# A change to a kernel

A Trainium2 kernel in raw Bass. Each change is traced through the code before it is run; then its result is given, and at the end why.

## The inputs

From the reference program:

~~~python
kernel_name = 'mk_audio_tower_d1_tok_audfeat512_r4_236433'
~~~

The reference program's inputs, by name, type and shape:

~~~text
x: float32 [16, 64, 750]
L0_tok_w1: float32 [202, 808]
L0_tok_b1: float32 [808]
L0_tok_w2: float32 [808, 128]
L0_tok_b2: float32 [128]
L0_attn_W_qkv: float32 [128, 1536]
L0_attn_W_out: float32 [512, 128]
L0_attn_b_out: float32 [128]
L0_ffn_Wr: float32 [128, 8]
L0_ffn_W1: float32 [8, 128, 512]
L0_ffn_b1: float32 [8, 512]
L0_ffn_W2: float32 [8, 512, 128]
L0_ffn_b2: float32 [8, 128]
~~~

## The kernel

This version passes the check below. Parts that the changes do not touch are left out, as marked.

~~~python
import math
from contextlib import ExitStack
import numpy as np
import concourse.bass as bass
from concourse import mybir
ds = bass.ds
class Tally:
    def __init__(self, sem):
        self.sem, self.base, self.k = sem, 0, 0
    def up(self, n=1):
        self.k += n
        return self.base + self.k
    def now(self):
        return self.base + self.k
    def enter(self, i, start, per):
        self.start, self.per, self.outer = start, per, self.base + self.k
        self.base, self.k = self.outer + (i - start) * per, 0
    def leave(self, trips):
        assert self.k == self.per, (self.k, self.per)
        self.base, self.k = self.outer + trips * self.per, 0
class Counts:
    def __init__(self, sems):
        self.t = {n: Tally(s) for n, s in sems.items()}
    def up(self, name, n=1):
        return self.t[name].up(n)
    def job(self, s):
        return s, self.t[f"slot{s}"].up()
    def enter(self, i, start, per):
        self.loop = per
        for n, k in per.items():
            self.t[n].enter(i, start, k)
    def leave(self, trips):
        for n in self.loop:
            self.t[n].leave(trips)
PLAN = [("score", 4), ("turn", 0), ("out", 1), ("turn", 1), ("relu", 2), ("score", 5), ("mix", 0),
# ... lines 36 to 41 left out
NO_JOB = ("mix", "relu", "relu next", "columns", "real imaginary", "magnitudes", "half phases",
          "every hidden")
BEFORE = ("hid", "emb", "col1", "qk", "v", "next", "relu next")
AFTER = (("out", 1), ("col2", 0), ("logit", 0))
FIRST = [("first", 0), ("first", 3), ("first", 2), ("first", 1), ("magnitudes", 2), ("emb", 0)]
START = [("columns", 3), ("half phases", 1), ("col1", 0), ("real imaginary", 3), ("qk", 0),
# ... lines 48 to 50 left out
END = [("out", 1), ("every hidden", 0), ("col2", 0), ("logit", 0)]
STEPS = [("residual", 1), ("second norm", 0), ("largest", 2), ("thresholds", 2), ("largest", 3), ("settle", 2),
         ("thresholds", 3), ("largest", 0), ("settle", 3), ("thresholds", 0),
         ("largest", 1), ("settle", 0), ("thresholds", 1), ("residual", 0), ("settle", 1), ("first norm", 0)]
STEPS_BEFORE = tuple((s, d) for s in ("largest", "thresholds", "settle") for d in (0, 1))
STEPS_AFTER = (("residual", 1), "second norm")
def steps(skip=()):
    return [(step, n) for step, n in STEPS
            if not (skip and (AFTER[0] in skip and (step in STEPS_AFTER or (step, n) in STEPS_AFTER)
                              or "next" in skip and (step, n) in STEPS_BEFORE
                              or "emb" in skip and step == "first norm"))]
# ... lines 62 to 75 left out
def per_round(rounds):
    n = {f"slot{s}": 0 for s in range(4)}
    at = 0
    for kind, k in PLAN:
        if kind not in NO_JOB:
            n[f"slot{at % 3}"] += rounds
            at += 1
        elif kind == "mix" and k % 4 == 0:
            n["slot3"] += rounds
    return n
def audio_tower(nc, x, tok_w1, tok_b1, tok_w2, tok_b2, w_qkv, w_out, b_out, w_r, e_w1, e_b1, e_w2, e_b2,
                cos_c, sin_c, out):
    f32, bf16, i32 = mybir.dt.float32, mybir.dt.bfloat16, mybir.dt.int32
    ALU, ACT, AX = mybir.AluOpType, mybir.ActivationFunctionType, mybir.AxisListType
    RMAX, RADD = bass.bass_isa.ReduceOp.max, bass.bass_isa.ReduceOp.add
    P = 128
    B, CH, T = x.shape
    PATCH = 200
    S = -(-T // PATCH)
    BINS = PATCH // 2 + 1
    HALF = PATCH // 2
    HID = tok_w1.shape[1]
    D = tok_w2.shape[1]
    MT = HID // P
    MR = HID - MT * P
    DH = 64
    HALVES = ((0, MR), (DH, DH + MR))
    ROWS = B * CH
    PARTS = ROWS * S // 1024
    NTOK = ROWS * S
    NT = NTOK // P
    G = NTOK // 512
    SEQ = NTOK // B
    HEADS = 8
    INNER = HEADS * DH
    E = w_r.shape[1]
    F = e_w1.shape[2]
    GE = E - 1
    CAP = min(1024, NTOK)
    CT = CAP // P
    EPS = 1e-5
    TINY = 1e-36
    SIGN, PI_BITS = -2147483648, 0x40490FDB
    LOWEST = -3.0e38
    rows2 = nc.dram_tensor("rows2", (NTOK, D), f32, kind="Internal").ap()
    plane = [nc.dram_tensor(f"plane{e}", (NTOK, D), f32, kind="Internal").ap() for e in range(GE)]
    ctx = ExitStack()
    with ctx:
        def sb(name, shape, dt=f32):
            return ctx.enter_context(nc.sbuf_tensor(name, shape, dt))
# ... lines 126 to 190 left out
        NS = 8
# ... lines 192 to 226 left out
        JB = 8
        BITS = 30
# ... lines 229 to 232 left out
        pr = cut([P, E, NT])
        seg32 = cut([P, E, NT])
        sel = cut([P, E, NT], bf16)
# ... lines 236 to 263 left out
        NZ = 2
        z = [cut([P, NT, D]) for i in range(NZ)]
        every_y = z[1]
        every_w = cut([P, NT])
# ... lines 268 to 288 left out
        ps = [ctx.enter_context(nc.psum_tensor(f"ps{i}", [P, 1024], f32)) for i in range(4)]
# ... lines 290 to 303 left out
        sems = {n: None if n.startswith("slot") and n[4:].isdigit() else ctx.enter_context(nc.semaphore(n))
                for n in names}
        block = ctx.enter_context(nc.Block())
        def layernorm(v, c, tiles, to, between):
# ... lines 308 to 313 left out
            v.drain()
            v.tensor_scalar(var_eps[:, :], mv[:, :, 1], EPS, None, ALU.add).then_inc(sems["ve_ok"], 1)
            between()
            v.wait_ge(sems["rstd_ok"], c.up("rstd_ok"))
# ... lines 318 to 322 left out
        def _(sp):
# ... lines 324 to 327 left out
            def part_in(i):
                sp.wait_ge(sems["fold_used"], i + 1)
                sp.dma_start(x_cur[:, :, 0:T], xr[i * (2 * P):(i + 1) * (2 * P), :].rearrange("(t p) n -> p t n", p=P))\
                    .then_inc(sems["x_in"], 16)
# ... lines 332 to 360 left out
            def rows_out(t):
                sp.wait_ge(sems["xn2_ok"], c.up("xn2_ok"))
                sp.dma_start(rows2[ds(t * 512, 512), :].rearrange("(j p) d -> p j d", p=P),
                             xn2[:, :, :]).then_inc(sems["rows_out"], 16)
# ... lines 365 to 376 left out
            def weights_in(e):
                p = e % 2
                sp.wait_ge(sems["ew_used"], e + 1)
                sp.dma_start(ew1[p][:, :], e_w1[e, :, :]).then_inc(sems[f"ew_in{p}"], 16)
                sp.dma_start(ew2[p][:, :, :], e_w2[e, :, :].rearrange("(k f) d -> f k d", f=P))\
                    .then_inc(sems[f"ew_in{p}"], 16)
                sp.dma_start(eb1[p][:, :], e_b1[e, :].rearrange("(k f) -> f k", f=P),
                             allow_slow_non_contiguous=True).then_inc(sems[f"ew_in{p}"], 16)
                sp.dma_start(eb2[p][:, :], e_b2[e, :].partition_broadcast(P)).then_inc(sems[f"ew_in{p}"], 16)
            def scattered(e):
                sp.wait_ge(sems[f"y_out{e % 2}"], (e // 2 + 1) * (16 * CT))
            for e in range(2):
                weights_in(e)
            for e in range(2, GE):
                weights_in(e)
            for e in range(GE - 2, GE):
                scattered(e)
                if e < GE - 1:
                    sp.dma_start(z[0][:, :, :], plane[e].rearrange("(p j) d -> p j d", p=P)).then_inc(sems["z_in0"], 16)
            last = plane[GE - 1].rearrange("(p j) d -> p j d", p=P)
            for q in range(4):
                rows = slice(q * NT // 4, (q + 1) * NT // 4)
# ... lines 399 to 405 left out
        def _(g):
# ... lines 407 to 424 left out
            g.engine_nop().then_inc(sems["const"], 1)
            def power():
                g.wait_ge(sems["ve_ok"], c.up("ve_ok"))
                g.tensor_tensor(rstd[:, :], var_eps[:, :], minus_half[:, :], ALU.pow)\
                    .then_inc(sems["rstd_ok"], 1)
            def anymore(d):
                g.wait_ge(sems["more_ok"], c.up("more_ok"))
                g.sem_inc(sems["pool_held"], 1)
                g.tensor_reduce(more_all[0:1, d, :], more[:, d, :], AX.C, ALU.max)\
                    .then_inc(sems["anymore_ok"], 1)
            def attention_round(skip=()):
                for step, n in steps(skip):
                    if step in ("first norm", "second norm"):
                        power()
                    elif step == "thresholds":
                        anymore(n)
            power()
            anymore(0)
            anymore(1)
            power()
            attention_round(AFTER)
            with g.Fori(0, G // 2 - 2) as r:
                c.enter(r, 0, {"ve_ok": 4, "more_ok": 8})
                for _ in range(2):
                    attention_round()
                c.leave(G // 2 - 2)
            attention_round()
            attention_round(("hid", "emb"))
            attention_round(BEFORE)
            power()
            g.wait_ge(sems["every_w_in"], 64)
            left = vb2
            for n in range(3):
                g.tensor_copy(vb2_part[n][:, :], left[:, :])
                g.drain()
                if n < 2:
                    g.tensor_tensor(vb2_left[:, :], left[:, :], vb2_part[n][:, :], ALU.subtract)
                    left = vb2_left
                    g.drain()
            g.tensor_tensor(vb2_sum[:, :], vb2_part[0][:, :], ident[0:3, 0:1].to_broadcast([3, D]), ALU.mult)
            for n in range(1, 3):
                g.tensor_tensor(vb2_part[n][:, :], vb2_part[n][:, :], ident[0:3, n:n + 1].to_broadcast([3, D]), ALU.mult)
                g.drain()
                g.tensor_tensor(vb2_sum[:, :], vb2_sum[:, :], vb2_part[n][:, :], ALU.add)
                g.drain()
            g.memset(vb2_one[:, :], 1.0)
            g.drain()
            g.engine_nop().then_inc(sems["b2_ok"], 1)
            g.wait_ge(sems["mx_in"], 1)
            g.partition_all_reduce(all_max[:, :], lg_max[:, :], P, RMAX).then_inc(sems["mx_ok"], 1)
            g.wait_ge(sems["sm_in"], 1)
            g.partition_all_reduce(all_sum[:, :], ex_sum[:, :], P, RADD).then_inc(sems["sm_ok"], 1)
            g.wait_ge(sems["ex_ok"], 1)
            g.tensor_copy(vals[:, :, :, 0], iota_r[:, 0:NT].unsqueeze(1).to_broadcast([P, E, NT]))
            g.tensor_copy(vals[:, :, :, 1], iota_p[:, :].unsqueeze(1).to_broadcast([P, E, NT]))
            g.wait_ge(sems["round_ok"], 1)
            g.tensor_tensor(rest[:, :, :], pr[:, :, :], vals[:, :, :, 2], ALU.subtract).then_inc(sems["rest_ok"], 1)
            g.wait_ge(sems["round_ok"], 2)
            g.tensor_tensor(vals[:, :, :, 4], rest[:, :, :], vals[:, :, :, 3], ALU.subtract)
            g.drain()
            g.engine_nop().then_inc(sems["vals_ok"], 1)
            g.wait_ge(sems["rows_out"], 16 * G + 1)
            def gather(e, p, half=range(CT)):
                g.wait_ge(sems["slots_ok"], e + 1)
                g.wait_ge(sems["xg_used"], e + 1)
                g.sem_inc(sems["pool_held"], 1)
                for s in half:
                    g.indirect_dma_start(xg[p][:, s, :], None, rows2[:, :],
                                         bass.IndirectOffsetOnAxis(ap=gather_at[p][:, s:s + 1], axis=0))\
                        .then_inc(sems[f"xg_in{p}"], 16)
            def scatter(e):
                p = e % 2
                g.wait_ge(sems["y_ok"], e * 2 + 1)
                g.sem_inc(sems["pool_held"], 1)
                for s in range(CT):
                    if s == CT // 2:
                        if e:
                            g.wait_ge(sems[f"y_out{1 - p}"], ((e - 1) // 2 + 1) * (16 * CT))
                            g.sem_inc(sems["y_free"], 1)
                        if 0 < e < GE - 1:
                            if e == 1:
                                g.wait_ge(sems["every_ok"], 1)
                                g.sem_inc(sems["pool_held"], 1)
                            else:
                                g.wait_ge(sems["acc"], (e - 1) * 16)
                                g.sem_inc(sems["pool_held"], 1)
                            g.dma_start(h[:, :, :].rearrange("p j d -> p (j d)"),
                                        plane[e - 1].rearrange("(p j) d -> p (j d)", p=P), accum_op=ALU.add,
                                        max_dma_last_dim=8192).then_inc(sems["acc"], 16)
                        g.wait_ge(sems["y_ok"], e * 2 + 2)
                        g.sem_inc(sems["pool_held"], 1)
                    g.indirect_dma_start(plane[e][:, :], bass.IndirectOffsetOnAxis(ap=add_at[p][:, s:s + 1], axis=0),
                                         y[p][:, s, :], None).then_inc(sems[f"y_out{p}"], 16)
            g.sem_inc(sems["y_free"], 2)
            for e in range(4):
                gather(e, e % 2)
            g.wait_ge(sems["planes_in"], 16 * (GE - 1))
            for e in range(GE - 4):
                scatter(e)
                gather(e + 4, e % 2)
            for e in range(GE - 4, GE):
                scatter(e)
            g.engine_nop().then_inc(sems["issued"], 1)
        @block.scalar
        def _(a):
# ... lines 530 to 532 left out
            def filled(job):
                a.wait_ge(sems[f"full{job[0]}"], job[1])
            def empty(job, dst, cols, func=ACT.Copy, **kw):
                filled(job)
                s = job[0]
                a.activation(dst, ps[s][:, 0:cols], func, **kw).then_inc(sems[f"free{s}"], 1)
            def every_gelu(i, part, job):
                filled(job)
                s = job[0]
                for q in range(2):
                    m = part * 2 + q
                    last = a.activation(vh[i % 2][:, m, :], ps[s][:, q * 512:(q + 1) * 512], ACT.Gelu,
                                        bias=vb1[:, m:m + 1])
                last.then_inc(sems[f"free{s}"], 1)
            def columns(i):
                for s, (k, dst) in enumerate(((BINS, even_t), (HALF - 1, odd_t))):
                    filled(c.job(s))
                    for t in range(2):
                        last = a.activation(
                            dst[:, t * 512:(t + 1) * 512].rearrange("k (r s) -> k s r", s=S),
                            ps[s][0:k, t * 512:(t + 1) * 512].rearrange("k (s r) -> k s r", s=S), ACT.Copy)
                    last.then_inc(sems[f"free{s}"], 1)
            def real_imaginary(i):
                if i > 1:
                    a.wait_ge(sems["ratio_ok"], i - 1)
                filled(c.job(2))
                a.activation(re[i % 2][:, :], ps[2][0:BINS, :], ACT.Copy)
                a.drain().then_inc(sems["re_ok"], 1)
                filled(c.job(3))
                a.activation(im[i % 2][:, :], ps[3][0:BINS, :], ACT.Identity, bias=zero[0:BINS, :])
                a.drain().then_inc(sems["im_ok"], 1)
                a.activation(re_sq[:, :], ps[2][0:BINS, :], ACT.Square).then_inc(sems["free2"], 1)
                a.activation(im_sq[:, :], ps[3][0:BINS, :], ACT.Square).then_inc(sems["free3"], 1)
                a.drain().then_inc(sems["sq_ok"], 1)
            def magnitudes(i):
                a.wait_ge(sems["msq_ok"], i + 1)
                a.activation(f_mag[:, i * 1024:(i + 1) * 1024], mag_sq[:, :], ACT.Sqrt).then_inc(sems["mag_ok"], 1)
            def half_phases(i):
                a.wait_ge(sems["ratio_ok"], i + 1)
                for t in (2 * i, 2 * i + 1):
                    a.activation(f_ang[:, t * 512:(t + 1) * 512], f_ang[:, t * 512:(t + 1) * 512], ACT.Arctan)\
                        .then_inc(sems["atan_ok"], 1)
# ... lines 575 to 586 left out
            def attention_round(t, p, plan=PLAN, skip=()):
                for kind, n, job in walk(c, plan, skip):
                    if kind in ("first", "hid"):
                        filled(job)
                        for m in range(2 * n, min(2 * n + 2, MT)):
                            last = a.activation(hid[:, m, :], ps[job[0]][:, m % 2 * 512:(m % 2 + 1) * 512],
                                                ACT.Gelu, bias=b1c[:, m:m + 1])
                        if 2 * n == MT:
                            for r0, r1 in HALVES:
                                last = a.activation(hid_r[r0:r1, :], ps[job[0]][r0:r1, 0:256],
                                                    ACT.Gelu, bias=b1c[r0:r1, MT:MT + 1])
                        last.then_inc(sems[f"free{job[0]}"], 1)
                    elif kind == "emb":
                        filled(job)
                        a.activation(emb[:, :].rearrange("p (b n) -> p b n", b=2),
                                     ps[job[0]][:, :].rearrange("p (b n) -> p b n", b=2)[:, :, 0:2 * D], ACT.Copy)\
                            .then_inc(sems[f"free{job[0]}"], 1)
                    elif kind == "out":
                        empty(job, att[n][:, :], 2 * D)
                    elif kind == "logit":
                        filled(job)
                        a.activation(lg[:, :, ds((t - 1) * 4, 4)].rearrange("p e j -> p j e"),
                                     ps[job[0]][:, 0:4 * E].rearrange("p (j e) -> p j e", e=E), ACT.Copy)\
                            .then_inc(sems[f"free{job[0]}"], 1)
                    elif kind == "columns":
                        columns(n)
                    elif kind == "real imaginary":
                        real_imaginary(n)
                    elif kind == "magnitudes":
                        magnitudes(n)
                    elif kind == "half phases":
                        half_phases(n)
                    elif kind == "every hidden":
                        a.wait_ge(sems["every_w_in"], 64)
                        every_gelu(0, 0, job)
                    elif kind == "col1":
                        empty(job, xcur[:, :], 512)
                    elif kind == "col2":
                        empty(job, x2_all[:, ds((t - 1) * 512, 512)], 512)
                    elif kind == "qk":
                        empty(job, qk[1 - p][:, 2 * n:2 * n + 2, :].rearrange("p a n -> p (a n)"), 1024,
                              scale=DH ** -0.5 if n < 2 else 1.0)
                    elif kind == "v":
                        empty(job, v_sb[1 - p][:, 2 * n:2 * n + 2, :].rearrange("p a n -> p (a n)"), 1024)
                    elif kind in ("score", "next"):
                        empty(job, sc[n][:, :, :].rearrange("p a n -> p (a n)"), 1024)
                    elif kind in ("relu", "relu next"):
                        a.wait_ge(sems["tau_ok"], (t + 1 if kind == "relu next" else t) * 4 + (n // 2 + 1))
                        for r in range(4):
                            a.activation(prob[n % 2][:, r, :], sc[n][:, r, :], ACT.Relu,
                                         bias=minus_tau[:, n // 2, n % 2 * 4 + r:n % 2 * 4 + r + 1])
                        a.drain().then_inc(sems["relu_ok"], 1)
                    elif kind == "turn":
                        empty(job, prob_t[n % 2][:, :, :].rearrange("p a n -> p (a n)"), 1024)
                    elif kind == "mix" and n % 4 == 3:
                        empty(c.heads, o_t[:, :, :].rearrange("p a n -> p (a n)"), 1024)
            attention_round(-1, 1, FIRST)
# ... lines 644 to 654 left out
            a.wait_ge(sems["ex_in"], 1)
            a.activation(pr[:, :, :], lg[:, :, :], ACT.Exp).then_inc(sems["ex_ok"], 1)
            def halved(n, part, ok):
                a.wait_ge(sems[ok], 1)
                a.activation(half16[:, :, :], part[:, :, :], ACT.Copy)
                a.drain()
                a.activation(vals[:, :, :, 2 + n], half16[:, :, :], ACT.Copy)
                a.drain().then_inc(sems["round_ok"], 1)
            def every_out(i):
                empty(c.job(2), every_y[:, i * 4:(i + 1) * 4, :].rearrange("p j d -> p (j d)"), 512)
            halved(0, pr, "pr_ok")
            every_gelu(0, 1, c.job(3))
            every_gelu(1, 0, c.job(2))
            every_gelu(1, 1, c.job(1))
            every_out(0)
            every_gelu(2, 0, c.job(3))
            every_gelu(2, 1, c.job(1))
            halved(1, rest, "rest_ok")
            every_out(1)
            every_gelu(3, 0, c.job(3))
            every_gelu(3, 1, c.job(1))
            every_out(2)
            every_gelu(4, 0, c.job(3))
            every_gelu(4, 1, c.job(1))
            every_out(3)
            every_gelu(5, 0, c.job(3))
            every_gelu(5, 1, c.job(1))
            every_out(4)
            c.up("slot3", 1)
            every_gelu(6, 0, c.job(3))
            every_gelu(6, 1, c.job(1))
            every_out(5)
            a.drain().then_inc(sems["every_y_ok"], 1)
            c.up("slot0", BITS // 2 + 2)
            def expert_columns():
                empty(c.job(2), xg_t[:, :], 1024)
            def expert_gelus(n, p):
                a.wait_ge(sems[f"ew_in{p}"], (n + 1) * 64)
                for m in range(F // P):
                    empty(c.job(m % 2), eh[:, m, :], 1024, ACT.Gelu, bias=eb1[p][:, m:m + 1])
            expert_columns()
            expert_gelus(0, 0)
            expert_columns()
            c.up("slot3", 2)
            every_gelu(7, 0, c.job(3))
            every_gelu(7, 1, c.job(1))
            every_out(6)
            every_out(7)
            a.drain().then_inc(sems["every_y_ok"], 1)
            for e in range(1, GE):
                expert_gelus(e // 2, e % 2)
                if e + 1 < GE:
                    expert_columns()
        @block.tensor
        def _(t_):
            c = Counts(sems)
            mm = nc.tensor.matmul
            def slot(job):
                c.hidden.pop(job[0], None)
                t_.wait_ge(sems[f"free{job[0]}"], job[1])
                return ps[job[0]]
            def emptied(job):
                t_.wait_ge(sems[f"free{job[0]}"], job[1] + 1)
            def done(job, ins):
                ins.then_inc(sems[f"full{job[0]}"], 1)
            c.hidden = {}
            c.every = {}
            t_.sem_inc(sems["xg_used"], 2)
            t_.wait_ge(sems["const"], 1)
            def spectrum():
# ... lines 725 to 732 left out
                for s, basis, cols in ((2, cosb, even_t), (3, sinb, odd_t)):
# ... lines 734 to 738 left out
                    done(jobs[s], last)
            def every_hidden(i, part, job=None):
                job = job or c.job((2 if i == 1 else 3) if part == 0 else (1 if i else 3))
                c.every[i, part] = job
                o = slot(job)
                for q in range(2):
                    m = part * 2 + q
                    last = mm(o[:, q * 512:(q + 1) * 512], vw1[:, m * P:(m + 1) * P],
                              x2_all[:, i * 512:(i + 1) * 512], start=True, stop=True)
                done(job, last)
            def every_out(i, half):
                if half == 0:
                    if i == 0:
                        t_.wait_ge(sems["b2_ok"], 1)
                    for part in range(2):
                        emptied(c.every[i, part])
                    c.every_o = c.job(2)
                    slot(c.every_o)
                    mm(ps[2][:, 0:512].rearrange("p (j d) -> p j d", d=D), vb2_one[:, :],
                       vb2_sum[:, :].unsqueeze(1).to_broadcast([3, 4, D]), start=True, stop=False)
                for j in (0, 1) if half == 0 else (2, 3):
                    for k in range(F // P):
                        last = mm(ps[2][:, j * D:(j + 1) * D], vh[i % 2][:, k, j * P:(j + 1) * P], vw2[:, k, :],
                                  start=False, stop=(j == 3 and k == F // P - 1))
                if half == 1:
                    done(c.every_o, last)
# ... lines 765 to 904 left out
            def total(n, masks):
                job = c.job(0)
                o = slot(job)
                for k, mask in enumerate(masks):
                    t_.wait_ge(sems["cnt_in"], n + (k + 1))
                    rows = o[:, k * E * JB:(k + 1) * E * JB].rearrange("p (r j) -> p r j", j=JB)
                    for j in range(0, NT, JB):
                        last = mm(rows, ones[:, :], mask[:, :, j:j + JB], start=(j == 0), stop=(j + JB == NT))
                done(job, last)
# ... lines 914 to 944 left out
            def ranks(n, m):
                t_.wait_ge(sems["rk_in"], n + 1)
                job = c.job(0)
                o = slot(job)
                if m is eq:
                    rows = o[:, E * NT:E * (NT + JB)].rearrange("p (r j) -> p r j", j=JB)
                    for j in range(0, NT, JB):
                        mm(rows, ones[:, :], gt[:, :, j:j + JB], start=(j == 0), stop=(j + JB == NT))
                mm(o[:, 0:E * NT], not_before[:, :], m[:, :, :].rearrange("p e j -> p (e j)"), start=True, stop=True)
                done(job, mm(o[:, 512:512 + E * NT], ones[:, :], m[:, :, :].rearrange("p e j -> p (e j)"),
                             start=True, stop=True))
            ranks(0, eq)
            every_out(3, 1)
            ranks(1, sel)
            every_hidden(5, 0)
            every_hidden(5, 1)
            every_out(4, 0)
            def expert_slots(e, quarters=None):
                if quarters is None:
                    t_.wait_ge(sems["hot_ok"], e + 1)
                job = c.job(3)
                o = slot(job)
                for j in range(NT):
                    if quarters is not None and j % (NT // 4) == 0:
                        t_.wait_ge(sems["hot_quarter"], quarters + j // (NT // 4) + 1)
                    last = mm(o[:, 0:5 * CT], lo_hot[:, j, :], hi_val[:, j, :, :].rearrange("p v s -> p (v s)"),
                              start=(j == 0), stop=(j == NT - 1))
                done(job, last)
            def expert_columns(n, p):
                t_.wait_ge(sems[f"xg_in{p}"], (n + 1) * (16 * CT))
                job = c.job(2)
                o = slot(job)
                for s in range(CT):
                    last = nc.tensor.transpose(o[:, s * P:(s + 1) * P], xg[p][:, s, :], ident[:, :])
                done(job, last)
                return job
            def columns_used(job):
                emptied(job)
                t_.sem_inc(sems["xg_used"], 1)
            def expert_hidden(n, p, ahead=None):
                t_.wait_ge(sems[f"ew_in{p}"], (n + 1) * 64)
                jobs = []
                for m in range(F // P):
                    jobs.append(c.job(m % 2))
                    o = slot(jobs[-1])
                    for q in range(CAP // 512):
                        last = mm(o[:, q * 512:(q + 1) * 512], ew1[p][:, m * P:(m + 1) * P],
                                  xg_t[:, q * 512:(q + 1) * 512], start=True, stop=True)
                    done(jobs[-1], last)
                    if m == 1 and ahead is not None:
                        expert_slots(ahead)
                return jobs
            def expert_out(p, hidden):
                for job in hidden:
                    emptied(job)
                job = c.job(3)
                o = slot(job)
                for s in range(CT):
                    for k in range(F // P):
                        last = mm(o[:, s * D:(s + 1) * D], eh[:, k, s * P:(s + 1) * P], ew2[p][:, k, :],
                                  start=(k == 0), stop=(k == F // P - 1))
                    if s + 1 == CT // 2:
                        last.then_inc(sems["out_half"], 1)
                done(job, last)
            expert_slots(0, quarters=0)
            every_out(4, 1)
            every_hidden(6, 0)
            expert_slots(1, quarters=4)
            every_hidden(6, 1)
            every_out(5, 0)
            every_out(5, 1)
            columns_used(expert_columns(0, 0))
            hidden = expert_hidden(0, 0, 2)
            columns = expert_columns(0, 1)
            every_hidden(7, 0)
            every_hidden(7, 1)
            every_out(6, 0)
            expert_slots(3)
            every_out(6, 1)
            columns_used(columns)
            expert_out(0, hidden)
            every_out(7, 0)
            every_out(7, 1)
            for e in range(1, GE):
                hidden = expert_hidden(e // 2, e % 2)
                if e + 1 < GE:
                    columns = expert_columns((e + 1) // 2, (e + 1) % 2)
                    if e + 3 < GE:
                        expert_slots(e + 3)
                    columns_used(columns)
                expert_out(e % 2, hidden)
        @block.vector
        def _(v):
            c = Counts(sems)
            def filled(job):
                v.wait_ge(sems[f"full{job[0]}"], job[1])
                return ps[job[0]]
            def emptied(job):
                v.wait_ge(sems[f"free{job[0]}"], job[1] + 1)
            def free(job, ins):
                ins.then_inc(sems[f"free{job[0]}"], 1)
            v.sem_inc(sems["ew_used"], 2)
            v.wait_ge(sems["const"], 1)
            v.memset(x_cur[:, :, T:S * PATCH], 0.0)
            v.memset(go_w[:, :], 0.0)
            v.memset(zero[:, :], 0.0)
            v.memset(hid_r[:, :], 1.0)
            v.drain().then_inc(sems["zero_ok"], 1)
            def fold(i):
                xv = x_cur[:, :, :].rearrange("p t (s n) -> p (t s) n", n=PATCH)
                if i:
                    for s in range(2):
                        v.wait_ge(sems[f"full{s}"], i)
                v.wait_ge(sems["x_in"], (i + 1) * 16)
                v.tensor_copy(even[:, :, 0:BINS:HALF], xv[:, :, 0:BINS:HALF])
                v.tensor_tensor(even[:, :, 1:HALF], xv[:, :, 1:HALF], xv[:, :, PATCH - 1:HALF:-1], ALU.add)\
                    .then_inc(sems["fold"], 1)
                v.tensor_tensor(odd[:, :, :], xv[:, :, 1:HALF], xv[:, :, PATCH - 1:HALF:-1], ALU.subtract)\
                    .then_inc(sems["fold"], 1)
                v.drain().then_inc(sems["fold_used"], 1)
            def features(groups):
                for t in groups:
                    v.wait_ge(sems["atan_ok"], t + 1)
                    fa = f_ang[:, t * 512:(t + 1) * 512]
                    v.scalar_tensor_tensor(fa, fa, 2.0, f_cor[t // 2][:, t % 2 * 512:(t % 2 + 1) * 512],
                                           ALU.mult, ALU.add).then_inc(sems["feat_ok"], 1)
            def squares(i):
                r, m = re[i % 2], im[i % 2]
# ... lines 1073 to 1076 left out
                v.wait_ge(sems["re_ok"], i + 1)
                v.scalar_tensor_tensor(f_cor[i], r[:, :], 0.0, pi_im[:, :], ALU.is_lt, ALU.mult)
                v.wait_ge(sems["sq_ok"], i + 1)
                if i:
# ... lines 1081 to 1083 left out
            def ratios(i):
                part = slice(i * 1024, (i + 1) * 1024)
                r, m = re[i % 2], im[i % 2]
                v.wait_ge(sems["mag_ok"], i + 1)
                v.scalar_tensor_tensor(den[:, :].bitcast(i32), r[:, :].bitcast(i32), SIGN,
                                       f_mag[:, part].bitcast(i32), ALU.bitwise_and, ALU.bitwise_or)
                v.drain()
                v.tensor_tensor(den[:, :], den[:, :], r[:, :], ALU.add)
                v.drain()
                v.reciprocal(den[:, :], den[:, :])
                v.drain()
                v.tensor_tensor(f_ang[:, part], m[:, :], den[:, :], ALU.mult).then_inc(sems["ratio_ok"], 1)
            def largest(d, jobs, heads=(0, 1)):
                for u in heads:
                    emptied(jobs[u])
                v.sem_inc(sems["held"], 1)
                if 0 in heads:
                    v.drain()
                for r in range(4 * heads[0], 4 * heads[-1] + 4):
                    v.max(top[d % 2][:, r, 0:8], sc[2 * d + r // 4][:, r % 4, :])
# ... lines 1104 to 1132 left out
                v.sem_inc(sems["held"], 1)
# ... lines 1134 to 1185 left out
            def go_on():
                return v.value_load(go[0:1, 0:1], min_val=0, max_val=1) > 0
            def rest_of_refinement(d):
                newton(d)
                with v.If(go_on()):
                    newton(d)
                    with v.If(go_on()):
                        with v.Fori(0, 24):
                            with v.If(go_on()):
                                newton(d)
                            v.drain()
                        v.drain()
                v.drain()
            settled = Tally(None)
            def settle(d, more_follow):
                v.wait_ge(sems["anymore_ok"], c.up("anymore_ok"))
                v.sem_inc(sems["held"], 1)
# ... lines 1203 to 1214 left out
                nc.switch_bb(f"settled{n}")
                v.tensor_scalar(minus_tau[:, d, :], tau[:, d, :], -1.0, None, ALU.mult).then_inc(sems["tau_ok"], 1)
            def attention_round(t, skip=(), last=False):
                jobs = {(k, n): job for k, n, job in walk(c, PLAN, skip)}
                mine = steps(skip)
                closing = [n for step, n in mine if step == "settle"][-1]
                if not ahead:
                    ahead.append(v.mark_branch_hint_location())
                def pair(n):
                    kind, u = ("next", 2 * n) if n < 2 else ("score", 2 * n)
                    return [jobs[kind, u], jobs[kind, u + 1]]
                begun = None
                for (step, n), (following, after) in zip(mine, mine[1:] + [(None, None)]):
                    if step == "largest":
                        largest(n, pair(n), (1,) if n == begun else (0, 1))
                    elif step == "thresholds" and following == "largest":
                        begun = after
                        laced_thresholds(n, after, pair(after)[0])
                    elif step == "thresholds":
                        thresholds(n)
                    elif step == "settle":
                        settle(n, n != closing or not last)
                    elif step == "residual":
                        residual(jobs["out", n], t - n, n)
                    elif step == "second norm":
                        begun = 2
                        second_norm(t - 1, lambda: largest(2, pair(2), (0,)))
                    elif step == "first norm":
                        first_norm(jobs["emb", 1], t + 2)
            def residual(job, t, b):
                emptied(job)
                tiles = h[:, ds(t * 4 + 2 * b, 2), :]
                v.tensor_tensor(tiles, tiles, att[b][:, :].rearrange("p (j d) -> p j d", d=D), ALU.add)
            def first_norm(job, t):
                tiles = emb[:, :].rearrange("p (j d) -> p j d", d=D)
                emptied(job)
                v.sem_inc(sems["held"], 1)
                def kept():
                    v.tensor_tensor(h[:, ds(t * 4, 4), :], tiles, bob[:, :].unsqueeze(1).to_broadcast([P, 4, D]), ALU.add)
                layernorm(v, c, tiles, xn, kept).then_inc(sems["xn_ok"], 1)
            def second_norm(t, between):
                v.wait_ge(sems["rows_out"], t * 16 + 1)
                v.sem_inc(sems["held"], 1)
                layernorm(v, c, h[:, ds(t * 4, 4), :], xn2, between).then_inc(sems["xn2_ok"], 1)
# ... lines 1259 to 1316 left out
            v.drain()
            v.tensor_scalar(var_eps[:, :], mv[:, :, 1], EPS, None, ALU.add).then_inc(sems["ve_ok"], 1)
            v.wait_ge(sems["rows_out"], (G - 1) * 16 + 1)
            v.sem_inc(sems["held"], 1)
# ... lines 1321 to 1332 left out
            def over_tokens(m):
                return m[:, :].unsqueeze(2).to_broadcast([P, E, NT])
            def flat(m):
                return m[:, :, :].rearrange("p e j -> p (e j)")
# ... lines 1337 to 1340 left out
            v.wait_ge(sems["ex_ok"], 1)
            v.tensor_reduce(ex_sum[:, :], pr[:, :, :], AX.X, ALU.add).then_inc(sems["sm_in"], 1)
            v.wait_ge(sems["sm_ok"], 1)
            v.reciprocal(all_sum[:, :], all_sum[:, :])
            v.drain()
            v.tensor_tensor(pr[:, :, :], pr[:, :, :], over_tokens(all_sum), ALU.mult).then_inc(sems["pr_ok"], 1)
            def add_up(counts, rows):
                v.tensor_reduce(counts, ps[0][:, 0:rows * JB].rearrange("p (r j) -> p r j", j=JB), AX.X, ALU.add)\
                    .then_inc(sems["free0"], 1)
# ... lines 1350 to 1379 left out
            def ranks(mask):
                v.drain().then_inc(sems["rk_in"], 1)
                filled(c.job(0))
                if mask is eq:
                    v.tensor_reduce(above_thr[:, :], ps[0][:, E * NT:E * (NT + JB)].rearrange("p (r j) -> p r j", j=JB),
                                    AX.X, ALU.add)
                v.tensor_tensor_scan(flat(rank), flat(seg32), ps[0][:, 512:512 + E * NT], 0.0, ALU.mult, ALU.add)
                v.drain()
                if mask is eq:
                    v.tensor_scalar(wanted[:, :], above_thr[:, :], -1.0, float(CAP), ALU.mult, ALU.add)
                v.tensor_tensor(flat(rank), flat(rank), ps[0][:, 0:E * NT], ALU.add).then_inc(sems["free0"], 1)
                v.drain()
# ... lines 1392 to 1407 left out
            v.sem_inc(sems["held"], 1)
            def compared(j0, j1):
                for j in range(j0, j1):
                    v.tensor_scalar(lo_hot[:, j, :], iota_b[:, :], lo_e[:, j:j + 1], None, ALU.is_equal)
            def one_hots(e, first=False, quarters=False):
                v.tensor_copy(lo_e[:, :], lo_f[:, ds(e, 1), :].rearrange("p e j -> p (e j)"))
                v.drain()
                hi = hi_f[:, ds(e, 1), :].rearrange("p e j -> p (e j)")
                va = vals[:, ds(e, 1), :, :].rearrange("p e j n -> p (e j) n")
                if not first and not quarters:
                    compared(0, NT)
                v.tensor_tensor(hi_hot[:, :, :], iota_r[:, 1:CT + 1].unsqueeze(1).to_broadcast([P, NT, CT]),
                                hi.unsqueeze(2).to_broadcast([P, NT, CT]), ALU.is_equal)
                v.drain()
                v.tensor_tensor(hi_val[:, :, :, :], hi_hot[:, :, :].unsqueeze(2).to_broadcast([P, NT, 5, CT]),
                                va.unsqueeze(3).to_broadcast([P, NT, 5, CT]), ALU.mult)
                for q in range(4 if quarters else 0):
                    compared(q * NT // 4, (q + 1) * NT // 4)
                    v.drain().then_inc(sems["hot_quarter"], 1)
                for q in range(4 if first else 0):
                    rows = slice(q * NT // 4, (q + 1) * NT // 4)
                    v.tensor_tensor(lo_hot[:, rows, :], iota_b[:, :].unsqueeze(1).to_broadcast([P, NT // 4, P]),
                                    lo_e[:, rows].unsqueeze(2).to_broadcast([P, NT // 4, P]), ALU.is_equal)
                    v.drain().then_inc(sems["hot_quarter"], 1)
                v.drain().then_inc(sems["hot_ok"], 1)
            def slots(n, p, first=False):
                e = n * 2 + p
                job = c.job(3)
                free(job, v.tensor_copy(parts[:, :, :].rearrange("p v s -> p (v s)"), filled(job)[:, 0:5 * CT]))
                v.drain()
                if not first:
                    v.wait_ge(sems[f"xg_in{p}"], n * (16 * CT))
                v.scalar_tensor_tensor(gather_at[p][:, :], parts[:, 0, :], float(P), parts[:, 1, :], ALU.mult, ALU.add)
                v.drain().then_inc(sems["slots_ok"], 1)
                v.tensor_tensor(parts[:, 2, :], parts[:, 2, :], parts[:, 3, :], ALU.add)
                v.scalar_tensor_tensor(slot_i[:, ds(e, 1), :].rearrange("p e s -> p (e s)"), parts[:, 1, :], float(NT),
                                       parts[:, 0, :], ALU.mult, ALU.add)
                v.drain()
                v.tensor_tensor(slot_w[:, ds(e, 1), :].rearrange("p e s -> p (e s)"), parts[:, 2, :], parts[:, 4, :],
                                ALU.add)
                v.drain()
            def weighted(n, p):
                e = n * 2 + p
                v.wait_ge(sems[f"ew_in{p}"], (n + 1) * 64)
                v.wait_ge(sems["y_free"], e + 1)
                job = c.job(3)
                v.tensor_copy(add_at[p][:, :], slot_i[:, ds(e, 1), :].rearrange("p e s -> p (e s)"))
                w = slot_w[:, ds(e, 1), :].rearrange("p e s -> p (e s)")
                v.wait_ge(sems[f"ew_in{p}"], (n + 1) * 64)
                for half in range(2):
                    if half == 0:
                        v.wait_ge(sems["out_half"], e + 1)
                        v.sem_inc(sems["held"], 1)
                    else:
                        filled(job)
                        v.sem_inc(sems["held"], 1)
                    s0, s1 = half * CT // 2, (half + 1) * CT // 2
                    o3 = ps[3][:, s0 * D:s1 * D].rearrange("p (s d) -> p s d", d=D)
                    v.tensor_tensor(o3, o3, eb2[p][:, :].unsqueeze(1).to_broadcast([P, CT // 2, D]), ALU.add)
                    v.drain()
                    weigh = v.tensor_tensor(y[p][:, s0:s1, :], o3,
                                            w[:, s0:s1].unsqueeze(2).to_broadcast([P, CT // 2, D]), ALU.mult)
                    if half == 1:
                        free(job, weigh)
                        v.sem_inc(sems["ew_used"], 1)
                    v.drain().then_inc(sems["y_ok"], 1)
            def every_added(groups):
                for j in range(groups.start * 4, groups.stop * 4):
                    v.scalar_tensor_tensor(h[:, j, :], every_y[:, j, :], every_w[:, j:j + 1], h[:, j, :],
                                           ALU.mult, ALU.add)
            c.up("slot3", 5)
            one_hots(0, first=True)
            slots(0, 0, first=True)
            c.up("slot3", 1)
            one_hots(1, quarters=True)
            slots(0, 1, first=True)
            one_hots(2)
            slots(1, 0)
            c.up("slot3", 1)
            one_hots(3)
            slots(1, 1)
            v.tensor_tensor(every_w[:, :], pr[:, E - 1, :], sel[:, E - 1, :], ALU.mult)
            v.wait_ge(sems["every_y_ok"], 1)
            v.drain()
            every_added(range(0, 6))
            weighted(0, 0)
            v.wait_ge(sems["every_y_ok"], 2)
            v.sem_inc(sems["held"], 1)
            every_added(range(6, 8))
            v.drain().then_inc(sems["every_ok"], 1)
            for e in range(4, GE):
                one_hots(e)
                slots(e // 2, e % 2)
                weighted((e - 3) // 2, (e - 3) % 2)
            for e in range(GE - 3, GE):
                weighted(e // 2, e % 2)
            v.wait_ge(sems["issued"], 1)
            v.sem_inc(sems["held"], 1)
            v.wait_ge(sems["acc"], 16 * (GE - 2))
            v.sem_inc(sems["held"], 1)
            v.wait_ge(sems["z_in0"], 16)
            v.sem_inc(sems["held"], 1)
            v.tensor_tensor(h[:, :, :], h[:, :, :], z[0][:, :, :], ALU.add).then_inc(sems["z_used"], 1)
            v.drain()
            for q in range(4):
                rows = slice(q * NT // 4, (q + 1) * NT // 4)
                v.wait_ge(sems[f"zq_in{q}"], 16)
                v.sem_inc(sems["held"], 1)
                v.tensor_tensor(h[:, rows, :], h[:, rows, :], z[1][:, rows, :], ALU.add)\
                    .then_inc(sems["z_used"], 1)
_INS = ['x', 'L0_tok_w1', 'L0_tok_b1', 'L0_tok_w2', 'L0_tok_b2', 'L0_attn_W_qkv', 'L0_attn_W_out', 'L0_attn_b_out',
        'L0_ffn_Wr', 'L0_ffn_W1', 'L0_ffn_b1', 'L0_ffn_W2', 'L0_ffn_b2']
_OUT = ((16, 256, 128), 'float32')
def spectrum_bases(patch=200):
    k, n = np.arange(patch // 2 + 1), np.arange(patch // 2 + 1)
    angle = 2.0 * np.pi * ((n[:, None] * k[None, :]) % patch) / patch
    cosines, sines = np.cos(angle), -np.sin(angle)
    sines[:, 0] = 0.0
    sines[:, -1] = 0.0
    return cosines.astype(np.float32), sines[1:-1].astype(np.float32)
def build(nc, shapes):
    args = [nc.dram_tensor(f"in_{n}_dram", shape, dt, kind="ExternalInput").ap() for n, shape, dt in shapes]
    cosines, sines = spectrum_bases()
    cos_c = nc.dram_tensor("cosines", cosines.shape, mybir.dt.float32, kind="ExternalInput").ap()
    sin_c = nc.dram_tensor("sines", sines.shape, mybir.dt.float32, kind="ExternalInput").ap()
    out = nc.dram_tensor("out_0_dram", _OUT[0], mybir.dt.float32, kind="ExternalOutput").ap()
    audio_tower(nc, *args, cos_c, sin_c, out)
# ... lines 1535 to 1550 left out
~~~

## The check

Each version is built for the chip and then run in the instruction-level simulator with its race detector on. The run must end, and the outputs must be finite and agree with the reference within bounds. A version can fail by a data race, a semaphore race, a deadlock, NaN or inf, wrong values, a read of memory that it has not written, or a refusal by the build. The simulator fills memory that was never written with NaN and refuses most reads of bytes that still belong to an earlier tile.

## Change 1, to the kernel above

~~~diff
--- before.py
+++ after.py
@@ -451,7 +451,6 @@
             attention_round()
             attention_round(("hid", "emb"))
             attention_round(BEFORE)
-            power()
             g.wait_ge(sems["every_w_in"], 64)
             left = vb2
             for n in range(3):
@@ -470,6 +469,7 @@
             g.memset(vb2_one[:, :], 1.0)
             g.drain()
             g.engine_nop().then_inc(sems["b2_ok"], 1)
+            power()
             g.wait_ge(sems["mx_in"], 1)
             g.partition_all_reduce(all_max[:, :], lg_max[:, :], P, RMAX).then_inc(sems["mx_ok"], 1)
             g.wait_ge(sems["sm_in"], 1)
@@ -677,6 +677,7 @@
             every_gelu(4, 0, c.job(3))
             every_gelu(4, 1, c.job(1))
             every_out(3)
+            a.drain().then_inc(sems["every_y_ok"], 1)
             every_gelu(5, 0, c.job(3))
             every_gelu(5, 1, c.job(1))
             every_out(4)
@@ -981,7 +982,7 @@
             def columns_used(job):
                 emptied(job)
                 t_.sem_inc(sems["xg_used"], 1)
-            def expert_hidden(n, p, ahead=None):
+            def expert_hidden(n, p, ahead=None, behind=1):
                 t_.wait_ge(sems[f"ew_in{p}"], (n + 1) * 64)
                 jobs = []
                 for m in range(F // P):
@@ -991,7 +992,7 @@
                         last = mm(o[:, q * 512:(q + 1) * 512], ew1[p][:, m * P:(m + 1) * P],
                                   xg_t[:, q * 512:(q + 1) * 512], start=True, stop=True)
                     done(jobs[-1], last)
-                    if m == 1 and ahead is not None:
+                    if m == behind and ahead is not None:
                         expert_slots(ahead)
                 return jobs
             def expert_out(p, hidden):
@@ -1014,7 +1015,7 @@
             every_out(5, 0)
             every_out(5, 1)
             columns_used(expert_columns(0, 0))
-            hidden = expert_hidden(0, 0, 2)
+            hidden = expert_hidden(0, 0, 2, behind=0)
             columns = expert_columns(0, 1)
             every_hidden(7, 0)
             every_hidden(7, 1)
@@ -1026,12 +1027,9 @@
             every_out(7, 0)
             every_out(7, 1)
             for e in range(1, GE):
-                hidden = expert_hidden(e // 2, e % 2)
+                hidden = expert_hidden(e // 2, e % 2, e + 3 if e + 3 < GE else None)
                 if e + 1 < GE:
-                    columns = expert_columns((e + 1) // 2, (e + 1) % 2)
-                    if e + 3 < GE:
-                        expert_slots(e + 3)
-                    columns_used(columns)
+                    columns_used(expert_columns((e + 1) // 2, (e + 1) % 2))
                 expert_out(e % 2, hidden)
         @block.vector
         def _(v):
@@ -1481,24 +1479,27 @@
             c.up("slot3", 1)
             one_hots(1, quarters=True)
             slots(0, 1, first=True)
+            v.tensor_tensor(every_w[:, :], pr[:, E - 1, :], sel[:, E - 1, :], ALU.mult)
             one_hots(2)
+            v.wait_ge(sems["every_y_ok"], 1)
+            v.sem_inc(sems["held"], 1)
+            every_added(range(0, 4))
             slots(1, 0)
             c.up("slot3", 1)
             one_hots(3)
-            slots(1, 1)
-            v.tensor_tensor(every_w[:, :], pr[:, E - 1, :], sel[:, E - 1, :], ALU.mult)
-            v.wait_ge(sems["every_y_ok"], 1)
-            v.drain()
-            every_added(range(0, 6))
-            weighted(0, 0)
             v.wait_ge(sems["every_y_ok"], 2)
             v.sem_inc(sems["held"], 1)
-            every_added(range(6, 8))
-            v.drain().then_inc(sems["every_ok"], 1)
+            every_added(range(4, 6))
+            slots(1, 1)
             for e in range(4, GE):
                 one_hots(e)
+                weighted((e - 4) // 2, (e - 4) % 2)
                 slots(e // 2, e % 2)
-                weighted((e - 3) // 2, (e - 3) % 2)
+                if e == 4:
+                    v.wait_ge(sems["every_y_ok"], 3)
+                    v.sem_inc(sems["held"], 1)
+                    every_added(range(6, 8))
+                    v.drain().then_inc(sems["every_ok"], 1)
             for e in range(GE - 3, GE):
                 weighted(e // 2, e % 2)
             v.wait_ge(sems["issued"], 1)
~~~

### Trace

1. The diff, hunk by hunk.
 - Pool: the final `power()` (waits `ve_ok`, increments `rstd_ok`) moves behind the `vb2_*` work and `b2_ok`.
 - Scalar: an extra `every_y_ok` increment after `every_out(3)`.
 - PE: `expert_hidden` gains `behind`. Expert 0 issues `expert_slots(2)` after m=0. The loop issues `expert_slots(e+3)` inside `expert_hidden`, ahead of `expert_columns`.
 - Vector: `every_w` moves ahead of `one_hots(2)`. `every_added` becomes ranges 0-4, 4-6 and 6-8, on `every_y_ok` 1, 2 and 3. The single `weighted(0, 0)` is removed. The loop calls `weighted` for expert e-4 ahead of `slots(e)`. `every_ok` moves into the e == 4 trip.

2. Does the pool move create a cycle? Pool now waits `every_w_in` 64 before it serves the last `ve_ok`. The SP lines that load those weights are left out. Scalar already waits `every_w_in` at 64 for "every hidden" in `END`, which is listed before "col2". The printed lines therefore suggest that the load does not need the last norm, but this stays unproven. The `vb2_*` tensors and `rstd`/`var_eps` have separate names. Their allocations are left out.

3. Do the `every_y_ok` thresholds match the data? Scalar drains after groups 0..3 (value 1), after 4 and 5 (value 2), and after 6 and 7 (value 3). Vector reads j 0..15 at 1, j 16..23 at 2 and j 24..31 at 3. One engine raises the semaphore, in program order, with each increment on a drain. The counts agree.

4. Is `every_w` complete before its first reader, now that the old `v.drain()` is gone? The Trainium skill says that a same-engine read after write on the Vector engine is not safe by program order alone. `one_hots(2)` lies between, with `v.drain()` after `lo_e` and a last `v.drain().then_inc(sems["hot_ok"], 1)`. The write is closed off. Whether `cut` lays `every_w` over something still live at the earlier point is in left-out lines.

5. Slot 3 jobs on PE, in order: slots(0), hidden(6,0), slots(1), slots(2), hidden(7,0), slots(3), out(0), then for e=1: slots(4), out(1); for e=2: slots(5), out(2). Moving `expert_slots` within `expert_hidden` leaves this order as it was, since m uses slots 0 and 1 and columns use slot 2. Scalar's `c.up("slot3", 1)` and `c.up("slot3", 2)` still skip slots(0), then slots(1) and slots(2).

6. Early Vector order: slots(0), skip one, slots(1), slots(2), skip one, slots(3). Then at e=4 come `weighted(0,0)` and `slots(2,0)`, which is out(0) then slots(4). At e=5: out(1), slots(5). These match PE.
 Could an earlier wait block? `expert_slots(2)` needs `hot_ok` 3, given by `one_hots(2)` before Vector waits `every_y_ok` 1. PE's slots(4) needs slot 3 freed by `weighted(0,0)`, which comes before Vector's `slots(2,0)`. `hot_ok` 5 is given before both. `every_y_ok` 3 needs only work that PE issues before its loop. No cycle here.

7. `one_hots(e)` rewrites `lo_hot` and `hi_val`. PE's previous read of them ends with `done(job, last)`, and `slots(e-1)` waits that `full3` first. This holds in the new order too, because `slots(3)` precedes `one_hots(4)` and `slots(e)` still ends each trip's use.

8. Pool in middle trips: `scatter(0)` needs `y_ok` 1 and 2 from `weighted(0,0)`; `gather(4)` needs `slots_ok` 5 from `slots(2,0)`. At e=6, `slots(3,0)` waits `xg_in0` at 3*16*CT, which is gathers 0, 2 and 4. Gather 4 needs `xg_used` 5: 2 at the start plus columns 0, 1 and 2. The last of these comes in PE's e=1 trip. At e=6 `weighted(2)` needs `y_free` 3, raised at the middle of `scatter(1)` before its `every_ok` wait. `every_ok` was in any case given at e=4. These trips advance.

9. Does every expert still get its `weighted`? Before: expert 0 alone, the loop gave e-3, so 1..GE-4, and the tail `for e in range(GE - 3, GE)` gave the last three. Now the loop `weighted((e - 4) // 2, (e - 4) % 2)` for e = 4..GE-1 gives 0..GE-5. The tail is unchanged at GE-3..GE-1. Expert GE-4 is in neither. With GE=7 as an illustration, the loop gives 0, 1, 2 and the tail gives 4, 5, 6, so 3 is missing.

10. Following the omission in general GE:
 - After the loop, `y_ok` is 2(GE-4), from experts 0..GE-5.
 - The tail's first call is e = GE-3. Its weights can arrive: `ew_used` is 2+(GE-4) = GE-2, which meets SP's `e + 1`.
 - Next it waits `y_free` at GE-2. Pool adds 2 at the start and one in each `scatter(e)` with e>=1, so GE-2 is reached only in the middle of `scatter(GE-4)`.
 - `scatter(GE-4)` begins with `g.wait_ge(sems["y_ok"], e * 2 + 1)`, which is 2(GE-4)+1. The value is 2(GE-4), and only Vector raises it.
 Vector waits for Pool and Pool waits for Vector.

11. Is there another way out on PE? `expert_out` of GE-3 calls `slot(job)`, which needs slot 3 freed after out(GE-4). Only Vector's `free(job, weigh)` does that. `out_half` therefore stays at GE-3, while Vector would need GE-2 even if it passed `y_free`. PE is stuck as well. SP waits in `scattered(GE-2)` or earlier.

12. Does E change this? The gathers and `range(GE - 4)` assume GE >= 4. With GE = 4 the loop is empty, expert 0 is never weighted and `every_ok` is never raised, so the stop remains. For larger GE step 10 applies.

13. Weighing. Certain on every schedule: expert GE-4 gets no `weighted`, so Pool's `y_ok` wait and Vector's `y_free` wait hold each other, with PE stopped on `free3`. The hidden `every_w_in` ordering could only bring a similar stop earlier. A race from aliasing in `cut` is merely possible and rests on unseen lines. The forecast is a deadlock near the end of the expert phase.

Verdict before the run: it deadlocks (chance of passing: 2 in 100).

### Result

The version deadlocked.

~~~text
DeadlockException: Deadlock detected!
simulate(): machine quiescent with 41 timeline(s) still parked — deadlock:
  Core 0: PL waits for DVE, DVE waits for PL.
  The program has branches, so an instruction said to be still to come may never run.
  Core 0: PL is stuck at I-656 (EventSemaphor
~~~

## Trying a fix

Steps 9 and 10 found it: "PL waits for DVE, DVE waits for PL" is the `y_ok`/`y_free` pair, likely with PL's cut-off I-656 on `y_ok`. Expert GE-4 needs its `weighted`; starting the tail at GE-4 supplies it and keeps the loop's new lag.

~~~diff
--- before.py
+++ after.py
@@ -1501,5 +1501,5 @@
                     every_added(range(6, 8))
                     v.drain().then_inc(sems["every_ok"], 1)
-            for e in range(GE - 3, GE):
+            for e in range(GE - 4, GE):
                 weighted(e // 2, e % 2)
             v.wait_ge(sems["issued"], 1)
~~~

The loop now covers experts 0 to GE-5 and the tail GE-4 to GE-1, so `y_ok` reaches 2*GE. Slot 3 alternates as on PE: slots(GE-1), then out(GE-4) onward. `y_free`, `ew_used` and `xg_used` each have their earlier supplier. The remaining risk is an aliasing race or stale value in the final expert trips, resting on left-out lines; most of the moved early code likely ran before the stop. Chance of passing: 88 in 100.

The patched version passed the check.

The run confirms that the missing call for expert GE-4 was the fault and that no second fault lay behind it in the simulator; the patched version was not run on a chip. The patch cures the fault and gives up no part of the change; the only waits that it adds are those inside the missing `weighted` call. A single `weighted` call for GE-4 between loop and tail would serve equally. The pass covers the moved `power()` and the earlier `every_w` only together, not each alone.

## Why change 1 failed

The rule comes from the code: each expert must be weighted once, in order, since Pool's thresholds count two `y_ok` per expert. Before the change, `weighted(0, 0)` and the e-3 calls covered 0 to GE-4, so the tail from GE-3 was right. A chip would be harmed too: the failing code leaves both waits unsatisfiable, and the Trainium skill's page on debugging hangs lists unsatisfiable semaphore waits as a cause of hangs (not run).

The trace in hindsight. Step 9 decided it by listing the experts covered by loop and tail, and step 10, which also holds, carried the gap to the two waits.

Step 2 left the moved `power()` unproven because SP lines are left out, and steps 4 and 13 left aliasing in `cut` open. The patched version keeps both edits and passes, which settles them for the simulator only. It also bears on step 12: with GE = 4 the empty loop would still never raise `every_ok`, so the pass implies a larger GE.

To carry over. When a software-pipelined loop changes its lag, here from e-3 to e-4, or a call before or after the loop is added or dropped, list the indices covered by prologue, loop and tail, and check that each occurs exactly once before trusting the semaphore counts.
